# A change to a kernel

A Trainium2 kernel in raw Bass. Each change is traced through the code before it is run; then its result is given, and at the end why.

## The inputs

The reference program's inputs, by name, type and shape:

~~~text
x: float32 [64, 128, 384]
adj: float32 [64, 128, 128]
L0_gnn_W_left: float32 [2, 384, 384]
L0_gnn_W_right: float32 [2, 384, 384]
L0_gnn_W_lin: float32 [2, 384, 384]
L0_gnn_b_lin: float32 [2, 384]
L0_gnn_ln_a: float32 [2, 384]
L0_gnn_ln_b: float32 [2, 384]
L1_gnn_Wq: float32 [384, 384]
L1_gnn_Wk: float32 [384, 384]
L1_gnn_Wv: float32 [384, 384]
L1_gnn_bv: float32 [384]
L1_gnn_Wo: float32 [384, 384]
L1_gnn_bo: float32 [384]
~~~

## The kernel

This version passes the check below. Parts that the changes do not touch are left out, as marked.

~~~python
from contextlib import ExitStack
import concourse.bass as bass
from concourse import mybir
from concourse.alu_op_type import AluOpType as ALU
ACT = mybir.ActivationFunctionType
F32 = mybir.dt.float32
F16 = mybir.dt.float16
AX = mybir.AxisListType.X
P = 128
BU = 2
COLS = BU * P
HEADS = 12
GROUPS = 4
W_SCALE = 64.0
LEFT, RIGHT, LIN = (0, 3), (1, 4), (2, 5)
WQ, WK, WV, WO = 6, 7, 8, 9
MATS = 10
B_LIN, LN_A1, LN_B1, BV, BO = (0, 1), 2, 3, 4, 5
ROWS = 6
class Unit:
    def __init__(self, n, half, parity):
        self.n, self.half, self.parity = n, half, parity
    @property
    def first(self):
        return isinstance(self.n, int) and self.n == 0
def even(k):
    return Unit(2 * k, k, 0)
def odd(k):
    return Unit(2 * k + 1, k, 1)
def following(unit):
    return even(unit.half + 1) if unit.parity else odd(unit.half)
class Steps:
    def __init__(self, sem, names):
        self.sem, self.names = sem, names
    def at(self, unit, name, back=0):
        return (unit.n - back) * len(self.names) + self.names.index(name) + 1
class Banks:
    def __init__(self, uses, by_act, by_dve, filled, act_took, dve_took):
        self.banks, uses = uses, list(uses)
        self.uses = uses
        self.filled = Steps(filled, uses)
        self.act_took = Steps(act_took, [u for u in uses if by_act(u)])
        self.dve_took = Steps(dve_took, [u for u in uses if by_dve(u)])
        self.readers = [self.act_took, self.dve_took]
    def bank(self, use):
        return self.banks[use]
    def before(self, use):
        same = [other for other in self.uses if self.banks[other] == self.banks[use]]
        k = same.index(use)
        return same[k - 1], int(k == 0)
def graph_net_kernel(nc, x, adj, weights, rows, cols, out):
    N, S, H = x.shape
    assert S == P and H % P == 0
    HC = H // P
    D = H // HEADS
    UNITS = N // BU
    LOOPS = (UNITS - 2) // 2
    assert UNITS == 2 * LOOPS + 2 and HC * GROUPS == HEADS and D * GROUPS == P
    TEMPER = float(H) ** 0.5
    SCALE = float(H) ** -0.5
    UNBIAS = (H / (H - 1.0)) ** 0.5
# ... lines 62 to 64 left out
    with ExitStack() as ctx:
        def sb(name, shape, dt=F32):
            return ctx.enter_context(nc.sbuf_tensor(name, shape, dt))
        def sem(name):
            return ctx.enter_context(nc.semaphore(name))
        psum = ctx.enter_context(nc.psum_tensor("psum", [P, 8, 512], F32))
# ... lines 71 to 81 left out
        adj_nat = sb("adj_nat", [P, 2, BU, P])
        hT_hi = sb("hT_hi", [P, HC, COLS], F16)
        hT_lo = sb("hT_lo", [P, HC, COLS], F16)
        adjT = sb("adjT", [P, BU, P])
        side_mask = sb("side_mask", [P, BU, 2, P])
        m_hi = sb("m_hi", [P, HC, 2, COLS], F16)
        m_lo = sb("m_lo", [P, HC, 2, COLS], F16)
        lin = sb("lin", [P, BU, H + 1])
        masked = sb("masked", [P, BU, 2, P])
# ... lines 91 to 93 left out
        z = sb("z", [P, BU, H])
        h_T = sb("h_T", [P, HC, COLS])
        scaled = sb("scaled", [P, BU, H])
        shifted = sb("shifted", [P, BU, H])
# ... lines 98 to 107 left out
        residual = sb("residual", [P, BU, H])
        xT_hi = sb("xT_hi", [P, HC, COLS], F16)
        xT_lo = sb("xT_lo", [P, HC, COLS], F16)
        qk_hi = sb("qk_hi", [P, HC, 2, COLS], F16)
        qk_lo = sb("qk_lo", [P, HC, 2, COLS], F16)
        v = sb("v", [P, BU, H])
        probs = sb("probs", [P, BU, HEADS, P])
# ... lines 115 to 125 left out
        stats2 = sb("stats2", [P, BU, 6])
        moments2 = sb("moments2", [P, BU, 2])
        variance2 = sb("variance2", [P, BU])
        root2 = sb("root2", [P, BU])
        ln_shift2 = sb("ln_shift2", [P, BU])
        result = sb("result", [P, BU, H])
        x_loaded = [sem(f"x_loaded{p}") for p in range(2)]
        adj_loaded = [sem(f"adj_loaded{p}") for p in range(2)]
        weight_loaded = [sem(f"weight_loaded{k}") for k in range(3)]
        rows_loaded = sem("rows_loaded")
        weight_hi_ready = sem("weight_hi_ready")
        weight_ready = sem("weight_ready")
        const_set = sem("const_set")
        consts_ready = sem("consts_ready")
        rows_ready = sem("rows_ready")
        layer_banks = (("m{}_0", 0), ("m{}_1", 1), ("m{}_2", 2), ("lin{}_0", 3), ("u{}", 0), ("lin{}_1", 1),
                       ("ctx{}_0", 2), ("ctx{}_1", 3))
        l0 = Banks(
            {"xT0": 0, "xT1": 1, **{use.format(0): bank for use, bank in layer_banks},
             "hT0": 0, "hT1": 1, **{use.format(1): bank for use, bank in layer_banks}},
            lambda u: u[0] in "xmh",
            lambda u: u[0] in "xmluc",
            sem("l0_filled"), sem("l0_act_took"), sem("l0_dve_took"))
        normed = Steps(sem("normed"), ["ctx0_0", "ctx0_1", "ctx1_0", "ctx1_1"])
        l0.readers.append(normed)
        masks_ready = Steps(sem("masks_ready"), ["masks"])
        scores_ready = Steps(sem("scores_ready"), ["layer0", "layer1"])
        exp_ready = Steps(sem("exp_ready"), ["layer0", "layer1"])
        att_ready = Steps(sem("att_ready"), ["layer0", "layer1"])
        var_ready = Steps(sem("var_ready"), ["layer0", "layer1", "x1"])
        root_ready = Steps(sem("root_ready"), ["layer0", "layer1", "x1"])
        coef_ready = Steps(sem("coef_ready"), ["layer0", "layer1", "x1"])
        hT_ready = Steps(sem("hT_ready"), ["hi", "lo"])
        gain_ready = Steps(sem("gain_ready"), ["scaled"])
        x1_ready = Steps(sem("x1_ready"), ["x1"])
        l0_own = Steps(sem("l0_own"), [f"{s}{l}" for l in range(2) for s in ("stats", "spread", "scale")]
                       + ["shifted", "y", "ystats", "ymoments"])
        l1_uses = ["xT0", "xT1", "qk0", "qk1", "qk2", "s0_0", "s0_1", "s0_2", "s0_3", "v0",
                   "s1_0", "s1_1", "s1_2", "s1_3", "v1", "pT0_0", "pT0_1", "pT0_2", "oT0",
                   "pT1_0", "pT1_1", "pT1_2", "oT1", "y0", "y1"]
        in_turn = [use for use in l1_uses if use != "v0"]
        l1 = Banks(
            {use: 4 + in_turn.index(use) % 4 if use in in_turn else 3 for use in l1_uses},
            lambda u: u[0] in "xqpo",
            lambda u: u[0] in "xqsvoy",
            sem("l1_filled"), sem("l1_act_took"), sem("l1_dve_took"))
        residual_ready = Steps(sem("residual_ready"), ["residual"])
        extrema_ready = Steps(sem("extrema_ready"), ["graph0", "graph1"])
        probs_ready = Steps(sem("probs_ready"), ["graph0", "graph1"])
        prob_scale_ready = Steps(sem("prob_scale_ready"), ["graph0", "graph1"])
        probs_scaled = [Steps(sem(f"probs_scaled{b}"), [f"graph{b}"]) for b in range(BU)]
        var2_ready = Steps(sem("var2_ready"), ["y2"])
        root2_ready = Steps(sem("root2_ready"), ["y2"])
        coef2_ready = Steps(sem("coef2_ready"), ["y2"])
        result_ready = Steps(sem("result_ready"), ["result"])
        result_stored = sem("result_stored")
        l1_own = Steps(sem("l1_own"), ["nonzero0", "live0", "nonzero1", "live1", "inverse0", "inverse1",
                                       "stats2", "moments2"])
        def loads(unit):
            return 16 * unit.half + 16
        def bank0(use, a=0, b=512):
            return psum[:, l0.bank(use), a:b]
        def bank1(use, a=0, b=512):
            return psum[:, l1.bank(use), a:b]
        block = ctx.enter_context(nc.Block())
        @block.sync
        def _(sp):
            def load_x(p, n):
                sp.dma_start(x_nat[:, p, :, :], x_u[n]).then_inc(x_loaded[p], 16)
            def load_adj(p, n):
                sp.dma_start(adj_nat[:, p, :, :], adj_u[n]).then_inc(adj_loaded[p], 16)
            def store(c):
                sp.wait_ge(result_ready.sem, result_ready.at(c, "result"))
                sp.dma_start(out_u[c.n], result[:, :, :]).then_inc(result_stored, 16)
            def phase(a, b, c):
                sp.wait_ge(coef_ready.sem, coef_ready.at(b, "x1"))
                load_x(1 - a.parity, a.n + 1)
                if c is not None:
                    store(c)
                sp.wait_ge(l1.dve_took.sem, l1.dve_took.at(b, "s1_3"))
                load_adj(1 - a.parity, a.n + 1)
            load_x(0, 0)
            load_adj(0, 0)
            for w in range(MATS):
                if w >= 3:
                    sp.wait_ge(weight_ready, w - 2)
                sp.dma_start(stage[:, w % 3, :], weights[:, w]).then_inc(weight_loaded[w % 3], 16)
                if w == 1:
                    sp.dma_start(row[:, :, :], rows.partition_broadcast(P)).then_inc(rows_loaded, 16)
                    sp.dma_start(ln_col[:, :, :], cols).then_inc(rows_loaded, 16)
                if w == 2:
                    load_x(1, 1)
                    load_adj(1, 1)
            phase(odd(0), even(0), None)
            with sp.Fori(0, LOOPS - 1) as i:
                phase(even(i + 1), odd(i), even(i))
                phase(odd(i + 1), even(i + 1), odd(i))
            phase(even(LOOPS), odd(LOOPS - 1), even(LOOPS - 1))
            for c in (odd(LOOPS - 1), even(LOOPS), odd(LOOPS)):
                store(c)
            sp.wait_ge(result_stored, 16 * UNITS)
        @block.tensor
        def _(pe):
            def bank_free(banks, unit, use):
                old, back = banks.before(use)
                if back and unit.first:
                    return
                for took in banks.readers:
                    if old in took.names:
                        pe.wait_ge(took.sem, took.at(unit, old, back))
            def split_product(o, lhs, rhs, terms):
                last = None
                for t in range(terms):
                    for n, (lh, rh) in enumerate(((0, 0), (0, 1), (1, 0))):
                        last = pe.matmul(o, lhs(lh, t), rhs(rh, t), start=(t == 0 and n == 0),
                                         stop=(t == terms - 1 and n == 2))
                return last
            w_half, hT_half, m_half = (w_hi, w_lo), (hT_hi, hT_lo), (m_hi, m_lo)
            xT_half, qk_half, oT_half = (xT_hi, xT_lo), (qk_hi, qk_lo), (oT_hi, oT_lo)
            def transpose_rows(banks, unit, uses, source, extra=None):
                for k, use in enumerate(uses):
                    bank_free(banks, unit, use)
                    o = psum[:, banks.bank(use), :].rearrange("p (c b n) -> p c b n", c=2, b=BU)
                    for c in range(2 * k, min(2 * k + 2, HC)):
                        for b in range(BU):
                            last = pe.transpose(o[:, c % 2, b, :], source[:, b, c * P:(c + 1) * P], ident[:, :])
                    if k == 1 and extra is not None:
                        for b in range(BU):
                            last = pe.transpose(o[:, 1, b, :], extra[:, b, :], ident[:, :])
                    last.then_inc(banks.filled.sem, 1)
            def l0_xT(u):
                pe.wait_ge(x_loaded[u.parity], loads(u))
                pe.wait_ge(adj_loaded[u.parity], loads(u))
                transpose_rows(l0, u, ("xT0", "xT1"), x_nat[:, u.parity], adj_nat[:, u.parity])
            def l0_m(u, l, c):
                if c == 0 and l == 0:
                    pe.wait_ge(l0.act_took.sem, l0.act_took.at(u, "xT1"))
                    pe.wait_ge(l0.dve_took.sem, l0.dve_took.at(u, "xT1"))
                if c == 0 and l == 1:
                    pe.wait_ge(hT_ready.sem, hT_ready.at(u, "lo"))
                use = f"m{l}_{c}"
                bank_free(l0, u, use)
                for side, mat in enumerate((LEFT[l], RIGHT[l])):
                    last = split_product(bank0(use, side * COLS, (side + 1) * COLS),
                                         lambda h, t: w_half[h][:, mat, t, c * P:(c + 1) * P],
                                         lambda h, t: hT_half[h][:, t, :], HC)
                last.then_inc(l0.filled.sem, 1)
            def l0_lin(u, l, b, lender=None):
                use = f"lin{l}_{b}"
                bank_free(l0, u, use)
                if lender is not None:
                    pe.wait_ge(l1.dve_took.sem, l1.dve_took.at(lender, "v0"))
                split_product(bank0(use, 0, H), lambda h, t: hT_half[h][:, t, b * P:(b + 1) * P],
                              lambda h, t: w_half[h][:, LIN[l], t, :], HC).then_inc(l0.filled.sem, 1)
            def l0_u(u, l):
                use = f"u{l}"
                pe.wait_ge(l0.act_took.sem, l0.act_took.at(u, f"m{l}_2"))
                pe.wait_ge(l0.dve_took.sem, l0.dve_took.at(u, f"m{l}_2"))
                bank_free(l0, u, use)
                for b in range(BU):
                    for side in range(2):
                        k = 2 * b + side
                        last = split_product(bank0(use, k * P, (k + 1) * P),
                                             lambda h, t: m_half[h][:, t, side, b * P:(b + 1) * P],
                                             lambda h, t: hT_half[h][:, t, b * P:(b + 1) * P], HC)
                last.then_inc(l0.filled.sem, 1)
            def l0_ctx(u, l):
                pe.wait_ge(att_ready.sem, att_ready.at(u, f"layer{l}"))
                pe.wait_ge(l0.dve_took.sem, l0.dve_took.at(u, f"lin{l}_1"))
                for b in range(BU):
                    use = f"ctx{l}_{b}"
                    bank_free(l0, u, use)
                    pe.matmul(bank0(use, 0, H + 1), attT[:, b, :], lin[:, b, :], start=True,
                              stop=True).then_inc(l0.filled.sem, 1)
            def l0_hT(u):
                pe.wait_ge(normed.sem, normed.at(u, "ctx0_1"))
                pe.wait_ge(l0.dve_took.sem, l0.dve_took.at(u, "ctx0_1"))
                transpose_rows(l0, u, ("hT0", "hT1"), z)
            def l1_xT(u):
                pe.wait_ge(x1_ready.sem, x1_ready.at(u, "x1"))
                transpose_rows(l1, u, ("xT0", "xT1"), x1)
            def l1_qk(u, c):
                if c == 0:
                    pe.wait_ge(l1.act_took.sem, l1.act_took.at(u, "xT1"))
                    pe.wait_ge(l1.dve_took.sem, l1.dve_took.at(u, "xT1"))
                use = f"qk{c}"
                bank_free(l1, u, use)
                for side, mat in enumerate((WQ, WK)):
                    last = split_product(bank1(use, side * COLS, (side + 1) * COLS),
                                         lambda h, t: w_half[h][:, mat, t, c * P:(c + 1) * P],
                                         lambda h, t: xT_half[h][:, t, :], HC)
                last.then_inc(l1.filled.sem, 1)
            def l1_s(u, b):
                if b == 0:
                    pe.wait_ge(l1.act_took.sem, l1.act_took.at(u, "qk1"))
                    pe.wait_ge(l1.dve_took.sem, l1.dve_took.at(u, "qk1"))
                for g0 in (0, 2):
                    if b > 0:
                        bank_free(l1, u, f"s{b}_{g0 + 1}")
                    for c in range(HC):
                        if b == 0 and g0 == 0 and c == HC - 1:
                            pe.wait_ge(l1.act_took.sem, l1.act_took.at(u, f"qk{c}"))
                            pe.wait_ge(l1.dve_took.sem, l1.dve_took.at(u, f"qk{c}"))
                        for n, (lh, rh) in enumerate(((0, 0), (0, 1), (1, 0))):
                            for g in (g0, g0 + 1):
# ... lines 331 to 338 left out
            def l1_v(u, b):
                use = f"v{b}"
                if b > 0:
                    bank_free(l1, u, use)
                split_product(bank1(use, 0, H), lambda h, t: xT_half[h][:, t, b * P:(b + 1) * P],
                              lambda h, t: w_half[h][:, WV, t, :], HC).then_inc(l1.filled.sem, 1)
            def l1_pT(u, b):
                pe.wait_ge(probs_scaled[b].sem, probs_scaled[b].at(u, f"graph{b}"))
                for c in range(HC):
                    use = f"pT{b}_{c}"
                    bank_free(l1, u, use)
                    for k in range(4):
                        last = pe.transpose(bank1(use, k * P, (k + 1) * P), probs[:, b, 4 * c + k, :], ident[:, :])
                    last.then_inc(l1.filled.sem, 1)
            def l1_oT(u, b):
                use = f"oT{b}"
                pe.wait_ge(l1.act_took.sem, l1.act_took.at(u, f"pT{b}_{HC - 1}"))
                if b == 0:
                    pe.wait_ge(l1.dve_took.sem, l1.dve_took.at(u, "v1"))
                bank_free(l1, u, use)
                for c in range(HC):
                    for g in range(GROUPS):
                        head = c * GROUPS + g
                        last = pe.matmul(psum[g * D:(g + 1) * D, l1.bank(use), c * P:(c + 1) * P],
                                         v[:, b, head * D:(head + 1) * D], probsT[:, b, g * HC + c, :],
                                         start=True, stop=True)
                last.then_inc(l1.filled.sem, 1)
            def l1_y(u, b):
                use = f"y{b}"
                pe.wait_ge(l1.act_took.sem, l1.act_took.at(u, f"oT{b}"))
                pe.wait_ge(l1.dve_took.sem, l1.dve_took.at(u, f"oT{b}"))
                bank_free(l1, u, use)
                split_product(bank1(use, 0, H), lambda h, t: oT_half[h][:, b, t, :],
                              lambda h, t: w_half[h][:, WO, t, :], HC).then_inc(l1.filled.sem, 1)
            def phase(a, b, c, more=True):
                if c is not None:
                    l1_pT(c, 0)
                l0_m(a, 0, 0)
                if c is not None:
                    l1_oT(c, 0)
                l0_m(a, 0, 1)
                if c is not None:
                    l1_pT(c, 1)
                l0_m(a, 0, 2)
                if c is not None:
                    l1_oT(c, 1)
                l0_lin(a, 0, 0)
                if c is not None:
                    l1_y(c, 0)
                    l1_y(c, 1)
                l1_xT(b)
                l0_u(a, 0)
                l0_lin(a, 0, 1)
                l1_qk(b, 0)
                l0_ctx(a, 0)
                l1_qk(b, 1)
                l1_qk(b, 2)
                l0_hT(a)
                l1_s(b, 0)
                l1_v(b, 0)
                l0_m(a, 1, 0)
                l1_s(b, 1)
                l0_m(a, 1, 1)
                l0_m(a, 1, 2)
                l0_lin(a, 1, 0, lender=b)
                l0_u(a, 1)
                l0_lin(a, 1, 1)
                l1_v(b, 1)
                l0_ctx(a, 1)
                if more:
                    l0_xT(following(a))
            def l1_end(c):
                l1_pT(c, 0)
                l1_oT(c, 0)
                l1_pT(c, 1)
                l1_oT(c, 1)
                l1_y(c, 0)
                l1_y(c, 1)
            pe.wait_ge(consts_ready, 1)
            a = even(0)
            l0_xT(a)
            for l in range(2):
                pe.wait_ge(weight_ready, LIN[l])
                for c in range(HC):
                    l0_m(a, l, c)
                pe.wait_ge(weight_ready, LIN[l] + 1)
                l0_lin(a, l, 0)
# ... lines 426 to 428 left out
                if l == 0:
                    l0_hT(a)
            l0_xT(odd(0))
            pe.wait_ge(weight_ready, MATS)
            phase(odd(0), even(0), None)
# ... lines 434 to 436 left out
            phase(even(LOOPS), odd(LOOPS - 1), even(LOOPS - 1))
            phase(odd(LOOPS), even(LOOPS), odd(LOOPS - 1), more=False)
            l1_end(even(LOOPS))
            b = odd(LOOPS)
            l1_xT(b)
            for c in range(HC):
                l1_qk(b, c)
            pe.wait_ge(normed.sem, normed.at(b, "ctx1_1"))
            for g in range(BU):
                l1_s(b, g)
                l1_v(b, g)
            l1_end(b)
        @block.scalar
        def _(act):
            def flat(t, k, n):
                return t[:, 2 * k:2 * k + n, :].rearrange("p c n -> p (c n)")
            def weight_high(w):
                act.wait_ge(weight_loaded[w % 3], 16 * (w // 3) + 16)
                act.activation(w_hi[:, w].rearrange("p c n -> p (c n)"), stage[:, w % 3, :], ACT.Copy,
                               scale=W_SCALE).then_inc(weight_hi_ready, 1)
            def l0_xT(u):
                act.wait_ge(l0.filled.sem, l0.filled.at(u, "xT0"))
                act.activation(flat(hT_hi, 0, 2), bank0("xT0"), ACT.Copy).then_inc(l0.act_took.sem, 1)
                act.wait_ge(l0.filled.sem, l0.filled.at(u, "xT1"))
                act.activation(flat(hT_hi, 1, 1), bank0("xT1", 0, COLS), ACT.Copy)
                act.activation(adjT[:, :, :].rearrange("p b n -> p (b n)"), bank0("xT1", COLS), ACT.Copy)\
                   .then_inc(l0.act_took.sem, 1)
            def l0_m(u, l, c):
                act.wait_ge(l0.filled.sem, l0.filled.at(u, f"m{l}_{c}"))
                act.activation(m_hi[:, c].rearrange("p s n -> p (s n)"), bank0(f"m{l}_{c}"), ACT.Copy)\
                   .then_inc(l0.act_took.sem, 1)
            def l0_exp(u, l):
                act.wait_ge(scores_ready.sem, scores_ready.at(u, f"layer{l}"))
                act.activation(expT[:, :, :], scoreT[:, :, :], ACT.Exp, scale=1.0 / (W_SCALE * TEMPER))\
                   .then_inc(exp_ready.sem, 1)
            def l0_norm(u, l):
                act.wait_ge(coef_ready.sem, coef_ready.at(u, f"layer{l}"))
                for b in range(BU):
                    act.activation(z[:, b, :], bank0(f"ctx{l}_{b}", 0, H), ACT.Identity,
                                   bias=ln_shift[:, b:b + 1], scale=ln_scale[:, b:b + 1])\
                       .then_inc(normed.sem, 1)
            def l0_hT(u):
                for k, use in enumerate(("hT0", "hT1")):
                    act.wait_ge(l0.filled.sem, l0.filled.at(u, use))
                    for c in range(2 * k, min(2 * k + 2, HC)):
                        last = act.activation(h_T[:, c, :], bank0(use, c % 2 * COLS, (c % 2 + 1) * COLS), ACT.Relu,
                                              bias=ln_col[:, 1, c:c + 1], scale=ln_col[:, 0, c:c + 1])
                    last.then_inc(l0.act_took.sem, 1)
            def l0_x1(u):
                act.wait_ge(coef_ready.sem, coef_ready.at(u, "x1"))
                for b in range(BU):
                    last = act.activation(x1[:, b, :], y[:, b, :], ACT.Identity,
                                          bias=ln_shift[:, b:b + 1], scale=ln_scale[:, b:b + 1])
                last.then_inc(x1_ready.sem, 1)
            def l1_xT(u):
                for k, use in enumerate(("xT0", "xT1")):
                    n = 2 - k
                    act.wait_ge(l1.filled.sem, l1.filled.at(u, use))
                    act.activation(flat(xT_hi, k, n), bank1(use, 0, n * COLS), ACT.Copy).then_inc(l1.act_took.sem, 1)
            def l1_qk(u, c):
                act.wait_ge(l1.filled.sem, l1.filled.at(u, f"qk{c}"))
                act.activation(qk_hi[:, c].rearrange("p s n -> p (s n)"), bank1(f"qk{c}"), ACT.Copy)\
                   .then_inc(l1.act_took.sem, 1)
            def l1_exp(u, b, part):
                if part == 0:
                    act.wait_ge(extrema_ready.sem, extrema_ready.at(u, f"graph{b}"))
                for k in range(3 * part, 3 * part + 3):
                    last = act.activation(probs[:, b, k, :], probs[:, b, k, :], ACT.Exp,
                                          bias=minus_max[:, b, k:k + 1], accum_out=prob_sum[:, b, k:k + 1])
                if part == 3:
                    last.then_inc(probs_ready.sem, 1)
            def l1_pT(u, b):
                for c in range(HC):
                    act.wait_ge(l1.filled.sem, l1.filled.at(u, f"pT{b}_{c}"))
                    act.activation(probsT[:, b, 4 * c:4 * c + 4, :].rearrange("p k n -> p (k n)"),
                                   bank1(f"pT{b}_{c}"), ACT.Copy).then_inc(l1.act_took.sem, 1)
            def l1_oT(u, b):
                act.wait_ge(l1.filled.sem, l1.filled.at(u, f"oT{b}"))
                act.activation(oT_hi[:, b].rearrange("p c n -> p (c n)"), bank1(f"oT{b}", 0, H), ACT.Copy)\
                   .then_inc(l1.act_took.sem, 1)
            def l1_result(u):
                act.wait_ge(coef2_ready.sem, coef2_ready.at(u, "y2"))
                if not u.first:
                    act.wait_ge(result_stored, 16 * u.n)
                for b in range(BU):
                    last = act.activation(result[:, b, :], y2[:, b, :], ACT.Identity,
                                          bias=ln_shift2[:, b:b + 1], scale=root2[:, b:b + 1])
                last.then_inc(result_ready.sem, 1)
            def phase(a, b, c, more=True):
                if c is not None:
                    l1_pT(c, 0)
                l0_norm(b, 1)
                l0_m(a, 0, 0)
                if c is not None:
                    l1_oT(c, 0)
                l0_m(a, 0, 1)
                if c is not None:
                    l1_pT(c, 1)
                l0_m(a, 0, 2)
                if c is not None:
                    l1_oT(c, 1)
                l0_x1(b)
                l1_xT(b)
                l0_exp(a, 0)
                l1_qk(b, 0)
                if c is not None:
                    l1_result(c)
                l1_qk(b, 1)
                l0_norm(a, 0)
                l1_qk(b, 2)
                l0_hT(a)
                l0_m(a, 1, 0)
                l1_exp(b, 0, 0)
                l0_m(a, 1, 1)
                l1_exp(b, 0, 1)
                l0_m(a, 1, 2)
                l1_exp(b, 0, 2)
                l1_exp(b, 0, 3)
                l1_exp(b, 1, 0)
                l1_exp(b, 1, 1)
                l0_exp(a, 1)
                l1_exp(b, 1, 2)
                l1_exp(b, 1, 3)
                if more:
                    l0_xT(following(a))
            def l1_end(c):
                l1_pT(c, 0)
                l1_oT(c, 0)
                l1_pT(c, 1)
                l1_oT(c, 1)
                l1_result(c)
            for w in range(3):
                weight_high(w)
            act.wait_ge(rows_loaded, 32)
            a = even(0)
            l0_xT(a)
            for c in range(HC):
                l0_m(a, 0, c)
            for w in range(3, 6):
                weight_high(w)
            l0_exp(a, 0)
            l0_norm(a, 0)
            l0_hT(a)
            for c in range(HC):
                l0_m(a, 1, c)
            for w in range(6, MATS):
                weight_high(w)
            l0_exp(a, 1)
            l0_xT(odd(0))
            phase(odd(0), even(0), None)
            with act.Fori(0, LOOPS - 1) as i:
                phase(even(i + 1), odd(i), even(i))
                phase(odd(i + 1), even(i + 1), odd(i))
            phase(even(LOOPS), odd(LOOPS - 1), even(LOOPS - 1))
            phase(odd(LOOPS), even(LOOPS), odd(LOOPS - 1), more=False)
            b = odd(LOOPS)
            l0_norm(b, 1)
            l1_end(even(LOOPS))
            l0_x1(b)
            l1_xT(b)
            for c in range(HC):
                l1_qk(b, c)
            for g in range(BU):
                for part in range(4):
                    l1_exp(b, g, part)
            l1_end(b)
        @block.vector
        def _(dve):
            def flat(t, k, n):
                return t[:, 2 * k:2 * k + n, :].rearrange("p c n -> p (c n)")
            def weight_low(w):
                dve.wait_ge(weight_hi_ready, w + 1)
                dve.scalar_tensor_tensor(out=w_lo[:, w].rearrange("p c n -> p (c n)"), in0=stage[:, w % 3, :],
                                         scalar=W_SCALE, in1=w_hi[:, w].rearrange("p c n -> p (c n)"),
                                         op0=ALU.mult, op1=ALU.subtract).then_inc(weight_ready, 1)
            def low_half(banks, unit, use, lo, hi, n):
                dve.wait_ge(banks.act_took.sem, banks.act_took.at(unit, use))
                dve.tensor_tensor(lo, psum[:, banks.bank(use), 0:n], hi, ALU.subtract)\
                   .then_inc(banks.dve_took.sem, 1)
            def l0_xT(u):
                for k, use in enumerate(("xT0", "xT1")):
                    low_half(l0, u, use, flat(hT_lo, k, 2 - k), flat(hT_hi, k, 2 - k), (2 - k) * COLS)
            def l0_m(u, l, c):
                low_half(l0, u, f"m{l}_{c}", m_lo[:, c].rearrange("p s n -> p (s n)"),
                         m_hi[:, c].rearrange("p s n -> p (s n)"), 2 * COLS)
            def l0_lin(u, l, b):
                dve.wait_ge(l0.filled.sem, l0.filled.at(u, f"lin{l}_{b}"))
                dve.tensor_tensor(lin[:, b, 0:H], bank0(f"lin{l}_{b}", 0, H), row[:, B_LIN[l], :], ALU.add)\
                   .then_inc(l0.dve_took.sem, 1)
            def l0_scores(u, l):
                if l == 0:
                    dve.wait_ge(masks_ready.sem, masks_ready.at(u, "masks"))
                dve.wait_ge(l0.filled.sem, l0.filled.at(u, f"u{l}"))
                dve.tensor_tensor(masked[:, :, :, :].rearrange("p b s n -> p (b s n)"), bank0(f"u{l}"),
                                  side_mask[:, :, :, :].rearrange("p b s n -> p (b s n)"), ALU.mult)\
                   .then_inc(l0.dve_took.sem, 1)
                dve.wait_ge(l0.dve_took.sem, l0.dve_took.at(u, f"u{l}"))
                dve.tensor_tensor(scoreT[:, :, :], masked[:, :, 0, :], masked[:, :, 1, :], ALU.add)\
                   .then_inc(scores_ready.sem, 1)
            def l0_att(u, l):
                dve.wait_ge(exp_ready.sem, exp_ready.at(u, f"layer{l}"))
                dve.tensor_tensor(attT[:, :, :], expT[:, :, :], adjT[:, :, :], ALU.mult).then_inc(att_ready.sem, 1)
            def l0_stats(u, l):
                for b in range(BU):
                    dve.wait_ge(l0.filled.sem, l0.filled.at(u, f"ctx{l}_{b}"))
                    last = dve.bn_stats(stats[:, b, :], bank0(f"ctx{l}_{b}", 0, H))
                    if b == BU - 1:
                        last.then_inc(l0_own.sem, 1)
                    dve.tensor_scalar(eps_term[:, b:b + 1], bank0(f"ctx{l}_{b}", H, H + 1), 1e-3,
                                      W_SCALE * 1e-3 * 1e-10, ALU.mult, ALU.add).then_inc(l0.dve_took.sem, 1)
                moments_of(l0_own, u, f"stats{l}", stats, moments, var_ready.sem)
            def moments_of(own, u, step, source, target, done):
                dve.wait_ge(own.sem, own.at(u, step))
                dve.memset(pause[:, :], 0.0)
                for b in range(BU):
                    last = dve.bn_aggr(target[:, b, :], source[:, b, :])
                last.then_inc(done, 1)
            def l0_coef(u, l):
                dve.wait_ge(root_ready.sem, root_ready.at(u, f"layer{l}"))
                dve.wait_ge(l0.dve_took.sem, l0.dve_took.at(u, f"ctx{l}_1"))
                dve.scalar_tensor_tensor(out=spread[:, :], in0=root[:, :], scalar=UNBIAS, in1=eps_term[:, :],
                                         op0=ALU.mult, op1=ALU.add).then_inc(l0_own.sem, 1)
                dve.wait_ge(l0_own.sem, l0_own.at(u, f"spread{l}"))
                dve.reciprocal(ln_scale[:, :], spread[:, :]).then_inc(l0_own.sem, 1)
                dve.wait_ge(l0_own.sem, l0_own.at(u, f"scale{l}"))
                dve.scalar_tensor_tensor(out=ln_shift[:, :], in0=moments[:, :, 0], scalar=-1.0, in1=ln_scale[:, :],
                                         op0=ALU.mult, op1=ALU.mult).then_inc(coef_ready.sem, 1)
            def l0_hT(u):
                dve.wait_ge(l0.act_took.sem, l0.act_took.at(u, "hT1"))
                dve.tensor_copy(hT_hi[:, :, :], h_T[:, :, :]).then_inc(hT_ready.sem, 1)
                dve.wait_ge(hT_ready.sem, hT_ready.at(u, "hi"))
                dve.tensor_tensor(hT_lo[:, :, :], h_T[:, :, :], hT_hi[:, :, :], ALU.subtract)\
                   .then_inc(hT_ready.sem, 1)
            def l0_y(u):
# ... lines 671 to 685 left out
            def l0_y_coef(u):
                dve.wait_ge(root_ready.sem, root_ready.at(u, "x1"))
                dve.tensor_copy(ln_scale[:, :], root[:, :])
                dve.scalar_tensor_tensor(out=ln_shift[:, :], in0=moments[:, :, 0], scalar=-1.0, in1=root[:, :],
                                         op0=ALU.mult, op1=ALU.mult).then_inc(coef_ready.sem, 1)
            def l1_xT(u):
                for k, use in enumerate(("xT0", "xT1")):
                    low_half(l1, u, use, flat(xT_lo, k, 2 - k), flat(xT_hi, k, 2 - k), (2 - k) * COLS)
            def l1_qk(u, c):
                low_half(l1, u, f"qk{c}", qk_lo[:, c].rearrange("p s n -> p (s n)"),
                         qk_hi[:, c].rearrange("p s n -> p (s n)"), 2 * COLS)
            def l1_scores(u, b):
                if b == 0:
                    dve.wait_ge(adj_loaded[u.parity], loads(u))
                bias = adj_nat[:, u.parity, b, :].unsqueeze(1).to_broadcast([P, HC, P])
                for g in range(GROUPS):
                    use = f"s{b}_{g}"
                    dve.wait_ge(l1.filled.sem, l1.filled.at(u, use))
                    dve.scalar_tensor_tensor(out=probs[:, b, g * HC:(g + 1) * HC, :],
                                             in0=bank1(use, 0, H).rearrange("p (c n) -> p c n", c=HC),
                                             scalar=SCALE / (W_SCALE * W_SCALE), in1=bias,
                                             op0=ALU.mult, op1=ALU.add).then_inc(l1.dve_took.sem, 1)
            def l1_scale_probs(u, b):
                dve.wait_ge(prob_scale_ready.sem, prob_scale_ready.at(u, f"graph{b}"))
                dve.tensor_tensor(probs[:, b, :, :], probs[:, b, :, :],
                                  prob_scale[:, b, :].unsqueeze(2).to_broadcast([P, HEADS, P]), ALU.mult)\
                   .then_inc(probs_scaled[b].sem, 1)
            def l1_extrema(u, b):
                dve.wait_ge(l1.dve_took.sem, l1.dve_took.at(u, f"s{b}_3"))
                dve.tensor_reduce(minus_max[:, b, :], probs[:, b, :, :], AX, ALU.max, negate=True)
                dve.tensor_reduce(minimum[:, b, :], probs[:, b, :, :], AX, ALU.min)\
                   .then_inc(extrema_ready.sem, 1)
                dve.wait_ge(extrema_ready.sem, extrema_ready.at(u, f"graph{b}"))
                dve.tensor_scalar(max_nonzero[:, b, :], minus_max[:, b, :], 0.0, None, ALU.not_equal)\
                   .then_inc(l1_own.sem, 1)
                dve.wait_ge(l1_own.sem, l1_own.at(u, f"nonzero{b}"))
                dve.scalar_tensor_tensor(out=live[:, b, :], in0=minimum[:, b, :], scalar=0.0,
                                         in1=max_nonzero[:, b, :], op0=ALU.not_equal, op1=ALU.max)\
                   .then_inc(l1_own.sem, 1)
            def l1_prob_scale(u, b):
                dve.wait_ge(probs_ready.sem, probs_ready.at(u, f"graph{b}"))
                dve.reciprocal(inverse_sum[:, b, :], prob_sum[:, b, :]).then_inc(l1_own.sem, 1)
                dve.wait_ge(l1_own.sem, l1_own.at(u, f"inverse{b}"))
                dve.scalar_tensor_tensor(out=prob_scale[:, b, :], in0=live[:, b, :], scalar=1.0 / W_SCALE,
                                         in1=inverse_sum[:, b, :], op0=ALU.mult, op1=ALU.mult)\
                   .then_inc(prob_scale_ready.sem, 1)
            def l1_v(u, b):
                dve.wait_ge(l1.filled.sem, l1.filled.at(u, f"v{b}"))
                dve.tensor_tensor(v[:, b, :], bank1(f"v{b}", 0, H), row[:, BV, :], ALU.add)\
                   .then_inc(l1.dve_took.sem, 1)
            def l1_oT(u, b):
                low_half(l1, u, f"oT{b}", oT_lo[:, b].rearrange("p c n -> p (c n)"),
                         oT_hi[:, b].rearrange("p c n -> p (c n)"), H)
            def l1_y(u, b):
                if b == 0:
                    dve.wait_ge(residual_ready.sem, residual_ready.at(u, "residual"))
                dve.wait_ge(l1.filled.sem, l1.filled.at(u, f"y{b}"))
                dve.scalar_tensor_tensor(out=y2[:, b, :], in0=bank1(f"y{b}", 0, H), scalar=1.0 / W_SCALE,
                                         in1=residual[:, b, :], op0=ALU.mult, op1=ALU.add)\
                   .then_inc(l1.dve_took.sem, 1)
            def l1_stats(u):
                dve.wait_ge(l1.dve_took.sem, l1.dve_took.at(u, "y1"))
                for b in range(BU):
                    last = dve.bn_stats(stats2[:, b, :], y2[:, b, :])
                last.then_inc(l1_own.sem, 1)
                moments_of(l1_own, u, "stats2", stats2, moments2, l1_own.sem)
                dve.wait_ge(l1_own.sem, l1_own.at(u, "moments2"))
                dve.tensor_scalar(variance2[:, :], moments2[:, :, 1], 1e-5, None, ALU.add)\
                   .then_inc(var2_ready.sem, 1)
            def l1_coef(u):
                dve.wait_ge(root2_ready.sem, root2_ready.at(u, "y2"))
                dve.scalar_tensor_tensor(out=ln_shift2[:, :], in0=moments2[:, :, 0], scalar=-1.0, in1=root2[:, :],
                                         op0=ALU.mult, op1=ALU.mult).then_inc(coef2_ready.sem, 1)
            def phase(a, b, c, more=True):
                l0_m(a, 0, 0)
                l0_y(b)
                if c is not None:
                    l1_oT(c, 0)
                l0_m(a, 0, 1)
                l0_y_coef(b)
                l0_m(a, 0, 2)
                if c is not None:
                    l1_oT(c, 1)
                l0_lin(a, 0, 0)
                if c is not None:
                    l1_y(c, 0)
                    l1_y(c, 1)
                    l1_stats(c)
                l1_xT(b)
                l0_scores(a, 0)
                if c is not None:
                    l1_coef(c)
                l0_att(a, 0)
                l0_lin(a, 0, 1)
                l1_qk(b, 0)
                l0_stats(a, 0)
                l0_coef(a, 0)
                l1_qk(b, 1)
                l1_qk(b, 2)
                l0_hT(a)
                l1_scores(b, 0)
                l1_v(b, 0)
                l1_extrema(b, 0)
                l0_m(a, 1, 0)
                l1_scores(b, 1)
                l1_extrema(b, 1)
                l0_m(a, 1, 1)
                l0_m(a, 1, 2)
                l0_lin(a, 1, 0)
                l1_prob_scale(b, 0)
                l0_scores(a, 1)
                l0_lin(a, 1, 1)
                l0_att(a, 1)
                l1_v(b, 1)
                l0_stats(a, 1)
                if more:
                    l0_xT(following(a))
                l1_prob_scale(b, 1)
                l0_coef(a, 1)
                l1_scale_probs(b, 1)
            def l1_end(c):
                l1_oT(c, 0)
                l1_oT(c, 1)
                l1_y(c, 0)
                l1_y(c, 1)
                l1_stats(c)
                l1_coef(c)
            dve.memset(lin[:, :, H:H + 1], W_SCALE)
            for w in range(3):
                weight_low(w)
            dve.wait_ge(rows_loaded, 32)
            for r in (*B_LIN, BV):
                last = dve.tensor_scalar(row[:, r, :], row[:, r, :], W_SCALE, None, ALU.mult)
            last.then_inc(rows_ready, 1)
            dve.wait_ge(rows_ready, 1)
            a = even(0)
            l0_xT(a)
            for c in range(HC):
                l0_m(a, 0, c)
            for w in range(3, 6):
                weight_low(w)
            for l in range(2):
                if l == 1:
                    l0_coef(a, 0)
                    l0_hT(a)
                    for c in range(HC):
                        l0_m(a, 1, c)
                    for w in range(6, MATS):
                        weight_low(w)
                l0_lin(a, l, 0)
                l0_scores(a, l)
                l0_lin(a, l, 1)
                l0_att(a, l)
                l0_stats(a, l)
            l0_xT(odd(0))
            l0_coef(a, 1)
            phase(odd(0), even(0), None)
            with dve.Fori(0, LOOPS - 1) as i:
                phase(even(i + 1), odd(i), even(i))
                phase(odd(i + 1), even(i + 1), odd(i))
            phase(even(LOOPS), odd(LOOPS - 1), even(LOOPS - 1))
            phase(odd(LOOPS), even(LOOPS), odd(LOOPS - 1), more=False)
            b = odd(LOOPS)
            l1_end(even(LOOPS))
            l0_y(b)
            l0_y_coef(b)
            l1_xT(b)
            for c in range(HC):
                l1_qk(b, c)
            for g in range(BU):
                l1_scores(b, g)
                l1_v(b, g)
                l1_extrema(b, g)
            l1_prob_scale(b, 0)
            l1_prob_scale(b, 1)
            l1_scale_probs(b, 1)
            l1_end(b)
        @block.gpsimd
        def _(pool):
            def l0_masks(u):
                pool.wait_ge(l0.act_took.sem, l0.act_took.at(u, "xT1"))
                pool.tensor_tensor(side_mask[:, :, 0, :], adjT[:, :, :],
                                   tri_left[:, :].unsqueeze(1).to_broadcast([P, BU, P]), ALU.mult)
                pool.tensor_tensor(side_mask[:, :, 1, :], adj_nat[:, u.parity, :, :],
                                   tri_right[:, :].unsqueeze(1).to_broadcast([P, BU, P]), ALU.mult)\
                    .then_inc(masks_ready.sem, 1)
            def l0_root(u, l):
                pool.wait_ge(var_ready.sem, var_ready.at(u, f"layer{l}"))
                pool.tensor_tensor(root[:, :], moments[:, :, 1], half_power[:, :], ALU.pow)\
                    .then_inc(root_ready.sem, 1)
            def l0_gain(u):
                pool.wait_ge(normed.sem, normed.at(u, "ctx1_1"))
                pool.tensor_tensor(scaled[:, :, :], z[:, :, :],
                                   row[:, LN_A1:LN_A1 + 1, :].to_broadcast([P, BU, H]), ALU.mult)\
                    .then_inc(gain_ready.sem, 1)
            def l0_y_root(u):
                pool.wait_ge(var_ready.sem, var_ready.at(u, "x1"))
                pool.tensor_tensor(root[:, :], spread[:, :], minus_half_power[:, :], ALU.pow)\
                    .then_inc(root_ready.sem, 1)
            def l1_residual(u):
                pool.wait_ge(x1_ready.sem, x1_ready.at(u, "x1"))
                if not u.first:
                    pool.wait_ge(l1.dve_took.sem, l1.dve_took.at(u, "y1", back=1))
                pool.tensor_tensor(residual[:, :, :], x1[:, :, :],
                                   row[:, BO:BO + 1, :].to_broadcast([P, BU, H]), ALU.add)\
                    .then_inc(residual_ready.sem, 1)
            def l1_scale_probs(u, b):
                pool.wait_ge(prob_scale_ready.sem, prob_scale_ready.at(u, f"graph{b}"))
                pool.tensor_tensor(probs[:, b, :, :], probs[:, b, :, :],
                                   prob_scale[:, b, :].unsqueeze(2).to_broadcast([P, HEADS, P]), ALU.mult)\
                    .then_inc(probs_scaled[b].sem, 1)
            def l1_root(u):
                pool.wait_ge(var2_ready.sem, var2_ready.at(u, "y2"))
                pool.tensor_tensor(root2[:, :], variance2[:, :], minus_half_power[:, :], ALU.pow)\
                    .then_inc(root2_ready.sem, 1)
            def phase(a, b, c):
                l0_gain(b)
                l0_y_root(b)
                l0_masks(a)
                if c is not None:
                    l1_root(c)
                l1_residual(b)
                l0_root(a, 0)
                l1_scale_probs(b, 0)
                l0_root(a, 1)
# ... lines 911 to 943 left out
def kernel(x, adj, L0_gnn_W_left, L0_gnn_W_right, L0_gnn_W_lin, L0_gnn_b_lin, L0_gnn_ln_a, L0_gnn_ln_b,
# ... lines 945 to 950 left out
    H = x.shape[-1]
    HC = H // 128
# ... lines 953 to 963 left out
    args = [nc.dram_tensor(name, a.shape, _mybir.dt.from_np(a.dtype), kind="ExternalInput").ap()
            for name, a in arrays.items()]
    out = nc.dram_tensor("out_dram", x.shape, _mybir.dt.from_np(x.dtype), kind="ExternalOutput").ap()
# ... lines 967 to 969 left out
~~~

## The check

Each version is built for the chip and then run in the instruction-level simulator with its race detector on. The run must end, and the outputs must be finite and agree with the reference within bounds. A version can fail by a data race, a semaphore race, a deadlock, NaN or inf, wrong values, a read of memory that it has not written, or a refusal by the build. The simulator fills memory that was never written with NaN and refuses most reads of bytes that still belong to an earlier tile. The race detector takes semaphore waits and drains, with what follows from them, as order. Queue order serves between TensorE's matmuls and transposes, except in the row-tile case below; on another engine it does not order a compute instruction's write after an earlier compute instruction's read, whatever the distance. It also counts as data races, when nothing orders them, two engines on one PSUM bank and 32-partition quadrant, reads included; two matmuls from different row tiles of one tiling mode into one bank and quadrant; and two Pool instructions in which different Q7 cores both read or both write the same 16 partitions, the cores being counted from each operand's start partition. A wait on an engine's compute instruction covers its earlier compute instructions. Most reads of SBUF or PSUM bytes last written under another tensor's name are refused, padding included.

## Change 1, to the kernel above

~~~diff
--- before.py
+++ after.py
@@ -147,7 +147,8 @@
             lambda u: u[0] in "xmluc",
             sem("l0_filled"), sem("l0_act_took"), sem("l0_dve_took"))
         normed = Steps(sem("normed"), ["ctx0_0", "ctx0_1", "ctx1_0", "ctx1_1"])
-        l0.readers.append(normed)
+        adjT_ready = Steps(sem("adjT_ready"), ["xT1"])
+        l0.readers += [normed, adjT_ready]
         masks_ready = Steps(sem("masks_ready"), ["masks"])
         scores_ready = Steps(sem("scores_ready"), ["layer0", "layer1"])
         exp_ready = Steps(sem("exp_ready"), ["layer0", "layer1"])
@@ -458,9 +459,9 @@
                 act.wait_ge(l0.filled.sem, l0.filled.at(u, "xT0"))
                 act.activation(flat(hT_hi, 0, 2), bank0("xT0"), ACT.Copy).then_inc(l0.act_took.sem, 1)
                 act.wait_ge(l0.filled.sem, l0.filled.at(u, "xT1"))
-                act.activation(flat(hT_hi, 1, 1), bank0("xT1", 0, COLS), ACT.Copy)
+                act.activation(flat(hT_hi, 1, 1), bank0("xT1", 0, COLS), ACT.Copy).then_inc(l0.act_took.sem, 1)
                 act.activation(adjT[:, :, :].rearrange("p b n -> p (b n)"), bank0("xT1", COLS), ACT.Copy)\
-                   .then_inc(l0.act_took.sem, 1)
+                   .then_inc(adjT_ready.sem, 1)
             def l0_m(u, l, c):
                 act.wait_ge(l0.filled.sem, l0.filled.at(u, f"m{l}_{c}"))
                 act.activation(m_hi[:, c].rearrange("p s n -> p (s n)"), bank0(f"m{l}_{c}"), ACT.Copy)\
@@ -546,19 +547,19 @@
                 l1_qk(b, 2)
                 l0_hT(a)
                 l0_m(a, 1, 0)
+                l0_m(a, 1, 1)
+                l0_m(a, 1, 2)
                 l1_exp(b, 0, 0)
-                l0_m(a, 1, 1)
                 l1_exp(b, 0, 1)
-                l0_m(a, 1, 2)
+                l0_exp(a, 1)
                 l1_exp(b, 0, 2)
                 l1_exp(b, 0, 3)
                 l1_exp(b, 1, 0)
                 l1_exp(b, 1, 1)
-                l0_exp(a, 1)
+                if more:
+                    l0_xT(following(a))
                 l1_exp(b, 1, 2)
                 l1_exp(b, 1, 3)
-                if more:
-                    l0_xT(following(a))
             def l1_end(c):
                 l1_pT(c, 0)
                 l1_oT(c, 0)
@@ -710,9 +711,10 @@
                 dve.tensor_tensor(probs[:, b, :, :], probs[:, b, :, :],
                                   prob_scale[:, b, :].unsqueeze(2).to_broadcast([P, HEADS, P]), ALU.mult)\
                    .then_inc(probs_scaled[b].sem, 1)
-            def l1_extrema(u, b):
+            def l1_max(u, b):
                 dve.wait_ge(l1.dve_took.sem, l1.dve_took.at(u, f"s{b}_3"))
                 dve.tensor_reduce(minus_max[:, b, :], probs[:, b, :, :], AX, ALU.max, negate=True)
+            def l1_min(u, b):
                 dve.tensor_reduce(minimum[:, b, :], probs[:, b, :, :], AX, ALU.min)\
                    .then_inc(extrema_ready.sem, 1)
                 dve.wait_ge(extrema_ready.sem, extrema_ready.at(u, f"graph{b}"))
@@ -777,31 +779,33 @@
                     l1_coef(c)
                 l0_att(a, 0)
                 l0_lin(a, 0, 1)
+                l0_stats(a, 0)
                 l1_qk(b, 0)
-                l0_stats(a, 0)
                 l0_coef(a, 0)
                 l1_qk(b, 1)
                 l1_qk(b, 2)
                 l0_hT(a)
                 l1_scores(b, 0)
                 l1_v(b, 0)
-                l1_extrema(b, 0)
+                l1_max(b, 0)
                 l0_m(a, 1, 0)
                 l1_scores(b, 1)
-                l1_extrema(b, 1)
+                l1_min(b, 0)
                 l0_m(a, 1, 1)
                 l0_m(a, 1, 2)
+                l1_max(b, 1)
                 l0_lin(a, 1, 0)
-                l1_prob_scale(b, 0)
                 l0_scores(a, 1)
                 l0_lin(a, 1, 1)
                 l0_att(a, 1)
+                l1_min(b, 1)
                 l1_v(b, 1)
+                l1_prob_scale(b, 0)
                 l0_stats(a, 1)
                 if more:
                     l0_xT(following(a))
+                l0_coef(a, 1)
                 l1_prob_scale(b, 1)
-                l0_coef(a, 1)
                 l1_scale_probs(b, 1)
             def l1_end(c):
                 l1_oT(c, 0)
@@ -855,7 +859,8 @@
             for g in range(BU):
                 l1_scores(b, g)
                 l1_v(b, g)
-                l1_extrema(b, g)
+                l1_max(b, g)
+                l1_min(b, g)
             l1_prob_scale(b, 0)
             l1_prob_scale(b, 1)
             l1_scale_probs(b, 1)
@@ -863,7 +868,7 @@
         @block.gpsimd
         def _(pool):
             def l0_masks(u):
-                pool.wait_ge(l0.act_took.sem, l0.act_took.at(u, "xT1"))
+                pool.wait_ge(adjT_ready.sem, adjT_ready.at(u, "xT1"))
                 pool.tensor_tensor(side_mask[:, :, 0, :], adjT[:, :, :],
                                    tri_left[:, :].unsqueeze(1).to_broadcast([P, BU, P]), ALU.mult)
                 pool.tensor_tensor(side_mask[:, :, 1, :], adj_nat[:, u.parity, :, :],
~~~

### Trace

1. The diff in order.
- Setup: new semaphore `adjT_ready`, one step named "xT1". `l0.readers` gains it, so `bank_free` on TensorE may wait on it.
- ScalarE `l0_xT`: the `hT_hi` copy of bank xT1 (bank 1, columns 0:256) now increments `l0.act_took`. The `adjT` copy (bank 1, columns 256:512) increments `adjT_ready` instead.
- ScalarE `phase`: `l0_m(a,1,1)` and `(a,1,2)` come before the exps. `l0_exp(a,1)` moves up, and `l0_xT(following(a))` now precedes the last two exp parts.
- VectorE: `l1_extrema` splits into `l1_max` and `l1_min`.
- VectorE `phase`: `l0_stats(a,0)` goes before `l1_qk(b,0)`. The max/min pieces, `l1_prob_scale(b,0)` and `l0_coef(a,1)` move.
- VectorE tail: `l1_max` then `l1_min`.
- GpSimd `l0_masks` waits on `adjT_ready`.

2. Setup: does TensorE still hold bank 1 until both ScalarE reads end? The next use of bank 1 after "xT1" is "m0_1". `before("m0_1")` gives ("xT1", 0), and "xT1" is in the names of `act_took`, `dve_took` and now `adjT_ready`. Unit 0 waits `adjT_ready` >= 1 and unit n waits >= n+1; ScalarE increments it once per unit. TensorE's overwrite is therefore ordered after the `adjT` read. This closes at `if old in took.names: pe.wait_ge(...)`.

3. ScalarE `l0_xT`: who else reads bank 1 between its fill and its refill? VectorE does, through `low_half(l0, u, "xT1", ...)`:
`dve.wait_ge(banks.act_took.sem, banks.act_took.at(unit, use))`
`dve.tensor_tensor(lo, psum[:, banks.bank(use), 0:n], hi, ALU.subtract)`.
With k = 1, n is 256 and the bank is 1, on all 128 partitions.

For unit 0, `act_took` lists xT0, xT1, m0_0, and so on, so `at(u, "xT1")` is 2. In the old code the second increment came from the `adjT` copy, so reaching 2 meant both ScalarE reads of bank 1 were over. Now the value 2 comes from `act.activation(flat(hT_hi, 1, 1), bank0("xT1", 0, COLS), ACT.Copy).then_inc(l0.act_took.sem, 1)`. The `adjT` copy from `bank0("xT1", COLS)` is issued after that.

The question is whether anything orders VectorE's subtract against this later copy. VectorE waits on `adjT_ready` nowhere: its only printed waiters are GpSimd's `l0_masks` and TensorE's `bank_free`. In the other direction, the `adjT` copy waits on nothing beyond `l0.filled` for xT1, which is met before either read. So no wait joins the two reads.

4. Is that a conflict when both only read, at different columns? The Trainium skill's PSUM page says two different engines on the same bank and 32-partition quadrant at once raise a collision, ScalarE-read with VectorE-read included, even at disjoint columns. The check counts reads too. Both instructions span all four quadrants of bank 1, ScalarE on columns 256:512 and VectorE on 0:256.

Could the prologue hide it at unit 0? VectorE runs `weight_low(0..2)` and the row scaling first, which may delay it, but a delay is not an order. In `phase`, VectorE calls `l0_xT(following(a))` after `l0_stats(a,1)`; its waits there concern earlier units' work. For unit 1, `act_took` reaches its "xT1" value again with the first copy, so the pair repeats for every unit. Finding: an unordered bank-1 pair from unit 0 onward.

5. `masks_ready` might have covered it indirectly. `l0_scores(u, 0)` waits for it, and `l0_masks` waits for `adjT_ready`. But `l0_scores` comes after VectorE's `l0_xT` for that unit, so it orders only later VectorE work.

6. ScalarE reorder: can it deadlock? `l0_m(a,1,1)` waits for TensorE, which first runs `l1_s(b,1)`. That waits for VectorE to take score banks in `l1_scores`, which needs no ScalarE exp.
`l0_exp(a,1)` waits for `l0_scores(a,1)` on VectorE. What precedes it there is `l1_min(b,0)`, `l0_m`, `l1_max(b,1)` and `l0_lin`, none of which waits for exps placed after `l0_exp(a,1)`.
VectorE's `l1_prob_scale(b,0)` waits for `probs_ready` graph0, given at `l1_exp(b,0,3)`, which precedes ScalarE's `l0_xT`.
`l1_exp(b,1,0)` needs `l1_min(b,1)`. That follows `l0_att(a,1)`, whose exp has already been issued.
The xT fill on TensorE follows `l0_ctx(a,1)`, which needs `att_ready` and the lin1_1 take, and both come earlier. No cycle appears.

7. Does the earlier `l0_xT` overwrite live `adjT` or `hT_hi`? The last reader of `adjT` is `l0_att(a,1)`. TensorE's `l0_ctx(a,1)` waits for it before the xT fill, and ScalarE waits for that fill. TensorE's readers of `hT_hi`, in `l0_u` and `l0_lin`, precede the fill on the same queue. This closes at `act.wait_ge(l0.filled.sem, ...)`.

8. VectorE counts. `l0.dve_took` still runs u0, lin0_1, ctx0_0, ctx0_1. `l1.dve_took` keeps qk0, qk1, qk2, s0, v0, s1, v1. `l1_own` wants nonzero0, live0, nonzero1, live1, inverse0, inverse1. The new order is min 0, min 1, `prob_scale` 0, `prob_scale` 1, and the tail agrees.
`l0_stats(a,0)` needs ctx0 filled. TensorE puts `l1_qk(b,0)` before it, and that waits only for takes already issued (bank 6's last use, from the previous unit). It does not need VectorE's take of qk0. No hang.

9. `l1_max` increments nothing; is `minus_max` complete when read? VectorE and ScalarE wait for `extrema_ready`, raised by `l1_min`, and a wait on an engine's compute instruction covers its earlier compute instructions. Closed. `l0_masks` now waits for the copy that actually writes `adjT`, so that read is covered too.

10. Weighing. The queue moves and the counts close. The split of the xT1 increment does not: VectorE's subtract from bank 1 is released while ScalarE's `adjT` read of bank 1 is unordered with it. It is met at unit 0, on every schedule as the detector counts order, and ahead of any wrong value. A data race through a PSUM bank conflict is forecast.

Verdict before the run: it fails with a data race (chance of passing: 3 in 100).

### Result

The version failed with a data race.

~~~text
PsumBankConflict: PSUM bank conflict (core 0): DVE READ(psum) and the earlier Activation READ(psum) both use PSUM bank 1, partitions 0-31, and nothing orders them: the earlier instruction is Activation instruction #6 and engine DVE is only synchronized with Activation instructions through #5.
Prior Instruction I-3722 : ACT Activation out=[dt.float32@adjT_set:[[256, 128], [1, 256]]] in=[dt.float32@psum_set+768:[[4096, 128], [1, 256]], 0, 1, 0] func=ActivationFunctionType.Copy  update:S[adjT_ready]++1
Current Instruction I-4462 : DVE TensorTensor wait:S[l0_act_took]>=2 out=[dt.float16@hT_lo_set+512:[[768, 128], [1, 256]]] in=[dt.float32@psum_set+512:[[4096, 128], [1, 256]], dt.float16@hT_hi_set+512:[[768, 128], [1, 256]]] op=AluOpType.subtract  update:S[l0_dve_took]++1
~~~

## Trying a fix

Steps 3 and 4 found it. Activation #6 is the `adjT` copy (psum+768, update `adjT_ready`); DVE's subtract (psum+512) waits only for `l0_act_took`>=2, reached at #5. Issuing `adjT` first keeps both semaphores and makes that count cover both reads.

~~~diff
--- before.py
+++ after.py
@@ -460,7 +460,7 @@
                 act.activation(flat(hT_hi, 0, 2), bank0("xT0"), ACT.Copy).then_inc(l0.act_took.sem, 1)
                 act.wait_ge(l0.filled.sem, l0.filled.at(u, "xT1"))
-                act.activation(flat(hT_hi, 1, 1), bank0("xT1", 0, COLS), ACT.Copy).then_inc(l0.act_took.sem, 1)
                 act.activation(adjT[:, :, :].rearrange("p b n -> p (b n)"), bank0("xT1", COLS), ACT.Copy)\
                    .then_inc(adjT_ready.sem, 1)
+                act.activation(flat(hT_hi, 1, 1), bank0("xT1", 0, COLS), ACT.Copy).then_inc(l0.act_took.sem, 1)
             def l0_m(u, l, c):
                 act.wait_ge(l0.filled.sem, l0.filled.at(u, f"m{l}_{c}"))
~~~

`act_took` at "xT1" now comes from the later ScalarE read of bank 1, so VectorE's wait covers both reads in every unit. Counts per unit are unchanged, and `l0_masks` still waits for the write of `adjT`. No wait is added, so the swap brings no new deadlock cycle. The remaining risk is a fault in the moved exps, statistics or coefficients that the first conflict hid; the printed order shows none. Chance of passing: 90 in 100.

The patched version passed the check.

The run confirms that `adjT` first, `hT_hi` second closes the bank-1 conflict, and that the rest of change 1 passes with it; the patched version was not run on a chip. It cures the fault with no added wait. Given up is the release of the "xT1" count before the `adjT` copy; for VectorE's subtract that early release was itself the fault. The semaphore `adjT_ready` and the moved calls stay. A VectorE wait on `adjT_ready` before that subtract would also serve.

## Why change 1 failed

The Trainium skill's PSUM page gives the rule, and the check applies it: two different engines may not use one PSUM bank and quadrant unordered, two reads at disjoint columns included. Before the change, the "xT1" increment of `act_took` sat on the later of the two ScalarE reads, so VectorE's wait covered both.

A chip would be harmed where the two reads overlap: the page measured ScalarE-read with VectorE-read raising `PSUM_COLLISION` on 20/20 executes, mostly with wrong data.

The trace in hindsight. Step 3 decided it, by finding no wait that joins VectorE's subtract to the later `adjT` copy; step 4 supplied the rule for two reads. Both hold.

Step 7 lists TensorE's `hT_hi` readers as `l0_u` and `l0_lin`; `l0_m` reads it too and is likewise earlier on that queue. Step 8 names only bank 6's last use as what `l1_qk(b, 0)` waits for; it also waits for the ScalarE and VectorE takes of the same unit's "xT1", which both queues issue earlier as well, so its conclusion stands. Step 6 leans on `l1_s`, whose matmuls are partly left out.

The failing run stopped at this pair, so it did not settle steps 6 to 9. The patched version keeps the reordered exps and the max/min split and passes, which supports their closing in the simulator.

To carry over. When the increment that frees a PSUM bank for another engine is moved to an earlier instruction, check that no later read or write of the same bank and 32-partition quadrant by the first engine can run beside the second engine's access. Disjoint columns and read-only access do not excuse it.
